# Full build-time unrolling of every engine's runtime loops, in the graph front end with its LSTM phases and in the attention back end

A Trainium2 kernel in raw Bass, reviewed for correctness before it was run.

## The reference

~~~python
import numpy as np
import jax
import jax.numpy as jnp
def _softmax(x, axis=-1):
    return jax.nn.softmax(x, axis=axis)
def _gelu(x):
    return jax.nn.gelu(x, approximate=True)
def _silu(x):
    return jax.nn.silu(x)
def _sigmoid(x):
    return jax.nn.sigmoid(x)
def _layernorm(x, axis=-1, eps=1e-05):
    m = jnp.mean(x, axis=axis, keepdims=True)
    v = jnp.var(x, axis=axis, keepdims=True)
    return (x - m) / jnp.sqrt(v + eps)
def _scatter_add(tgt, idx, src, axis=0):
    return tgt.at[idx].add(src)
def _segment_sum(src, seg, n):
    return jax.ops.segment_sum(src, seg, n)
kernel_name = 'mk_adj_resnorm_d2_adj_r2_71ba31'
def setup_inputs(seed: int=0):
    np.random.seed(seed)
    _w = jnp.asarray
    def _rec_inputs():
        import jax
        import jax.numpy as jnp
        _gk = jax.random.key(seed)
        x = -0.000125 + 0.9999 * jax.random.normal(jax.random.fold_in(_gk, 1), (128, 128, 128), jnp.float32)
        _w = (1.0 + jnp.arange(128, dtype=jnp.float32)) ** (-0.5)
        _w = _w / _w.mean()
        _pij = jnp.clip(0.0625 * _w[:, None] * _w[None, :], 0.0, 1.0)
        _a = jax.random.uniform(jax.random.fold_in(_gk, 2), (128, 128)) < _pij
        _a = jnp.logical_or(_a, jnp.swapaxes(_a, -1, -2))
        _a = jnp.logical_or(_a, jnp.eye(128, dtype=bool))
        _af = _a.astype(jnp.float32)
        _af = _af * jax.random.uniform(jax.random.fold_in(_gk, 3), (128, 128), jnp.float32, 0.05, 0.000488281)
        adj = _af
        return (x, adj)
    x, adj = _rec_inputs()
    def _L0_gnn_setup():
        import jax, jax.numpy as jnp
        import numpy as np
        B, T, D, H = (64, 1024, 128, 128)
        MAX_SKIP = 4
        def _lstm_last(Wih, Whh, bih, bhh, xs):
            N, _, Hd = xs.shape
            bias = bih + bhh
            def step(carry, x_t):
                h, c = carry
                g = x_t @ Wih.T + h @ Whh.T + bias
                i, f, gg, o = jnp.split(g, 4, axis=-1)
                c = jax.nn.sigmoid(f) * c + jax.nn.sigmoid(i) * jnp.tanh(gg)
                h = jax.nn.sigmoid(o) * jnp.tanh(c)
                return ((h, c), None)
            init = (jnp.zeros((N, Hd), xs.dtype), jnp.zeros((N, Hd), xs.dtype))
            (h_last, _), _ = jax.lax.scan(step, init, jnp.swapaxes(xs, 0, 1))
            return h_last
        key = jax.random.key(seed)
        ks = jax.random.split(key, 8)
        s = 0.05
        x = jax.random.normal(ks[0], (B, T, D), jnp.float32)
        adj = jax.random.uniform(ks[1], (T, T), jnp.float32) / T
        Wg0 = jax.random.normal(ks[2], (D, H), jnp.float32) * s
        bg0 = jnp.zeros((H,), jnp.float32)
        Wg1 = jax.random.normal(ks[3], (H, H), jnp.float32) * s
        bg1 = jnp.zeros((H,), jnp.float32)
        Wih = jax.random.normal(ks[4], (MAX_SKIP, 4 * H, H), jnp.float32) * s
        Whh = jax.random.normal(ks[5], (MAX_SKIP, 4 * H, H), jnp.float32) * s
        bih = jax.random.normal(ks[6], (MAX_SKIP, 4 * H), jnp.float32) * s
        bhh = jax.random.normal(ks[7], (MAX_SKIP, 4 * H), jnp.float32) * s
        return dict(x=x, adj=adj, Wg0=Wg0, bg0=bg0, Wg1=Wg1, bg1=bg1, Wih=Wih, Whh=Whh, bih=bih, bhh=bhh)
    _L0_gnn_all = _L0_gnn_setup()
    _L0_gnn_in = {k: v for k, v in _L0_gnn_all.items() if k in ('Wg0', 'bg0', 'Wg1', 'bg1', 'Wih', 'Whh', 'bih', 'bhh')}
    del _L0_gnn_all
    def _L1_gnn_setup():
        import jax, jax.numpy as jnp
        import numpy as np
        BT, N, D, HEADS, E = (512, 64, 128, 4, 256)
        LRELU_SLOPE = 0.2
        EPS = 1e-08
        key = jax.random.key(seed)
        ks = jax.random.split(key, 8)
        d = D
        return {'H': jax.random.normal(ks[0], (BT, N, d), jnp.float32), 'W_lin': jax.random.normal(ks[1], (d, d), jnp.float32) / np.sqrt(d).astype(np.float32), 'W_val': jax.random.normal(ks[2], (d, d), jnp.float32) / np.sqrt(d).astype(np.float32), 'a': jax.random.normal(ks[3], (HEADS, d // HEADS), jnp.float32), 'W_out': jax.random.normal(ks[4], (d, d), jnp.float32) / np.sqrt(d).astype(np.float32), 'A0': jax.random.uniform(ks[5], (N, N), jnp.float32), 'src': jax.random.randint(ks[6], (E,), 0, N, jnp.int32), 'dst': jax.random.randint(ks[7], (E,), 0, N, jnp.int32)}
    _L1_gnn_all = _L1_gnn_setup()
    _L1_gnn_in = {k: v for k, v in _L1_gnn_all.items() if k in ('W_lin', 'W_val', 'a', 'W_out', 'src', 'dst')}
    del _L1_gnn_all
    return {'x': x, 'adj': adj, 'L0_gnn_Wg0': _L0_gnn_in['Wg0'], 'L0_gnn_bg0': _L0_gnn_in['bg0'], 'L0_gnn_Wg1': _L0_gnn_in['Wg1'], 'L0_gnn_bg1': _L0_gnn_in['bg1'], 'L0_gnn_Wih': _L0_gnn_in['Wih'], 'L0_gnn_Whh': _L0_gnn_in['Whh'], 'L0_gnn_bih': _L0_gnn_in['bih'], 'L0_gnn_bhh': _L0_gnn_in['bhh'], 'L1_gnn_W_lin': _L1_gnn_in['W_lin'], 'L1_gnn_W_val': _L1_gnn_in['W_val'], 'L1_gnn_a': _L1_gnn_in['a'], 'L1_gnn_W_out': _L1_gnn_in['W_out'], 'L1_gnn_src': _L1_gnn_in['src'], 'L1_gnn_dst': _L1_gnn_in['dst']}
def reference(x, adj, L0_gnn_Wg0, L0_gnn_bg0, L0_gnn_Wg1, L0_gnn_bg1, L0_gnn_Wih, L0_gnn_Whh, L0_gnn_bih, L0_gnn_bhh, L1_gnn_W_lin, L1_gnn_W_val, L1_gnn_a, L1_gnn_W_out, L1_gnn_src, L1_gnn_dst):
    import jax
    import jax.numpy as jnp
    def _L0_gnn_ref(x, adj, Wg0, bg0, Wg1, bg1, Wih, Whh, bih, bhh):
        import jax, jax.numpy as jnp
        import numpy as np
        B, T, D, H = (64, 1024, 128, 128)
        MAX_SKIP = 4
        def _lstm_last(Wih, Whh, bih, bhh, xs):
            N, _, Hd = xs.shape
            bias = bih + bhh
            def step(carry, x_t):
                h, c = carry
                g = x_t @ Wih.T + h @ Whh.T + bias
                i, f, gg, o = jnp.split(g, 4, axis=-1)
                c = jax.nn.sigmoid(f) * c + jax.nn.sigmoid(i) * jnp.tanh(gg)
                h = jax.nn.sigmoid(o) * jnp.tanh(c)
                return ((h, c), None)
            init = (jnp.zeros((N, Hd), xs.dtype), jnp.zeros((N, Hd), xs.dtype))
            (h_last, _), _ = jax.lax.scan(step, init, jnp.swapaxes(xs, 0, 1))
            return h_last
        h = jax.nn.relu(jnp.einsum('ts,bsh->bth', adj, x @ Wg0 + bg0))
        h = jax.nn.relu(jnp.einsum('ts,bsh->bth', adj, h @ Wg1 + bg1))
        Bv, Tv, Hd = h.shape
        for p in range(1, MAX_SKIP + 1):
            nw = Tv // p
            wins = h[:, :nw * p, :].reshape(Bv * nw, p, Hd)
            last = _lstm_last(Wih[p - 1], Whh[p - 1], bih[p - 1], bhh[p - 1], wins)
            idx = jnp.arange(nw) * p + (p - 1)
            h = h.at[:, idx, :].set(last.reshape(Bv, nw, Hd))
        return h
    def _L1_gnn_ref(H, W_lin, W_val, a, W_out, A0, src, dst):
        import jax, jax.numpy as jnp
        import numpy as np
        BT, N, D, HEADS, E = (512, 64, 128, 4, 256)
        LRELU_SLOPE = 0.2
        EPS = 1e-08
        bt, n, d = H.shape
        h, dh = a.shape
        Xq = (H @ W_lin.T).reshape(bt, n, h, dh)
        Xv = (H @ W_val.T).reshape(bt, n, h, dh)
        Qs = Xq[:, src]
        Kt = Xq[:, dst]
        e = jnp.einsum('behd,hd->beh', jax.nn.leaky_relu(Qs + Kt, LRELU_SLOPE), a)
        e = e + jnp.log(A0[src, dst] + EPS)[None, :, None]
        e_t = e.transpose(1, 0, 2)
        m = jax.ops.segment_max(e_t, src, num_segments=n)
        ex = jnp.exp(e_t - m[src])
        denom = jax.ops.segment_sum(ex, src, num_segments=n)
        attn = ex / denom[src]
        Vt = Xv[:, dst].transpose(1, 0, 2, 3)
        Y = jax.ops.segment_sum(attn[..., None] * Vt, src, num_segments=n)
        Y = Y.transpose(1, 0, 2, 3).reshape(bt, n, d)
        return Y @ W_out.T
    x = _layernorm(x + _L0_gnn_ref(x, adj, L0_gnn_Wg0, L0_gnn_bg0, L0_gnn_Wg1, L0_gnn_bg1, L0_gnn_Wih, L0_gnn_Whh, L0_gnn_bih, L0_gnn_bhh), axis=-1)
    x = _layernorm(x + _L1_gnn_ref(x, L1_gnn_W_lin, L1_gnn_W_val, L1_gnn_a, L1_gnn_W_out, adj, L1_gnn_src, L1_gnn_dst), axis=-1)
    return x
_drawn_inputs = setup_inputs
def setup_inputs(seed=0):
    import zlib
    import numpy as np
    out = dict(_drawn_inputs(seed))
    spreads = {'L0_gnn_bg0': (0.0, 0.8), 'L0_gnn_bg1': (0.0, 0.8)}
    factors = {'L0_gnn_Wg0': 8.0, 'L0_gnn_Wg1': 8.0, 'L0_gnn_Wih': 6.443, 'L0_gnn_Whh': 8.0}
    for name, (base, spread) in spreads.items():
        noise = np.random.default_rng([zlib.crc32(name.encode()), seed]).standard_normal(out[name].shape)
        drawn = base * np.exp(spread * noise) if base else spread * noise
        out[name] = jnp.asarray(drawn.astype(out[name].dtype))
    for name, factor in factors.items():
        out[name] = (out[name] * factor).astype(out[name].dtype)
    return out
~~~

## The kernel before

This version passed the check below.

Parts that the change does not touch are left out, as marked.

~~~python
from contextlib import ExitStack
import concourse.bass as bass
from concourse import mybir
from concourse.alu_op_type import AluOpType as ALU
F32 = mybir.dt.float32
F32R = mybir.dt.float32r
I32 = mybir.dt.int32
ACT = mybir.ActivationFunctionType
P = 128
BANK = 512
SKIPS = 4
GATES = 4
I, F, G, O = range(GATES)
LN_EPS = 1e-5
LOG_EPS = 1e-8
SLOPE = 0.2
FLT_MAX = 3.4028234e38
BT = 4
GNN_SLOTS = 4
def loop(engine, first, end):
    return engine.bass.Fori(first, end, engines=(engine.engine,), hint_back_edge=True)
class LstmPhase:
    def __init__(self, p, batches, pairs, n_batch, items_before, f_before, tiles_before):
        self.p, self.batches, self.pairs = p, batches, pairs
        self.windows = P // p
        self.width = batches * self.windows
        self.iters = n_batch // (batches * 2 * pairs)
        self.per_iter = 2 * p * pairs
        self.f_per_iter = 2 * (p - 1) * pairs
        self.items_before, self.f_before = items_before, f_before
        self.tiles_per_iter = 2 * pairs
        self.tiles_before = tiles_before
        self.tiles_after = tiles_before + self.iters * self.tiles_per_iter
        self.items_after = items_before + self.iters * self.per_iter
        self.f_after = f_before + self.iters * self.f_per_iter
    def body(self):
        forgets = 0
        for pair in range(self.pairs):
            for t in range(self.p):
                for s in range(2):
                    forgets += t > 0
                    yield 2 * pair + s, t, 2 * (pair * self.p + t) + s, forgets
def lstm_phases(n_batch):
    phases, items, forgets, tiles = [], 0, 0, 0
    for p, batches, pairs in ((1, 4, 4), (2, 8, 2), (3, 8, 2), (4, 16, 2)):
        phases.append(LstmPhase(p, batches, pairs, n_batch, items, forgets, tiles))
        items, forgets, tiles = phases[-1].items_after, phases[-1].f_after, phases[-1].tiles_after
    return phases
def front(nc, hT_hi, hT_lo, ident, adj_sb, psum, x, adj, Wg0, bg0, Wg1, bg1, Wih, Whh, bih, bhh):
    B = x.shape[0]
# ... lines 51 to 53 left out
    TW = BT * P
    DEG_LO, BIAS_LO = 32, 64
    RANKS = BIAS_LO + 1
    with ExitStack() as ctx:
        def sb(name, shape, dt=F32):
            return ctx.enter_context(nc.sbuf_tensor(name, shape, dt))
        def sem(name):
            return ctx.enter_context(nc.semaphore(name))
# ... lines 62 to 110 left out
        CREDIT = 2
        hi_bt = hT_hi[:, :].rearrange("p (n t b) -> p n t b", t=P, b=BT)
        lo_bt = hT_lo[:, :].rearrange("p (n t b) -> p n t b", t=P, b=BT)
        def by_batch(block):
            return block.rearrange("p (t b) -> p b t", b=BT)
        def batches_of(flat):
            return flat.rearrange("p (b t) -> p b t", b=BT)
        def windows_at(ph, view, it, tile, t):
            blocks = ph.batches // BT
            first = (it * (2 * ph.pairs) + tile) * blocks
            return view[:, bass.ds(first, blocks), t:t + (ph.windows - 1) * ph.p + 1:ph.p, :]
        def as_windows(ph, flat):
            return flat.rearrange("p (n w b) -> p n w b", n=ph.batches // BT, b=BT)
        W_BANKS = 4
        def w_bank(k):
            return 4 + k % W_BANKS
        block = ctx.enter_context(nc.Block())
        @block.sync
        def _(sp):
            sp.dma_start(adj_sb[:, :], adj).then_inc(adj_loaded, 16)
            sp.dma_start(wg0[:, :], Wg0).then_inc(gnn_w_loaded, 16)
            sp.dma_start(wg1, Wg1).then_inc(gnn_w_loaded, 16)
            for b in range(BT):
                sp.dma_start(bg0_raw[:, b, :], bg0.rearrange("(a h) -> a h", a=1).broadcast_to([RANKS, P])).then_inc(gnn_w_loaded, 16)
            sp.dma_start(bg1_raw, bg1.rearrange("(a h) -> a h", a=1).broadcast_to([RANKS, P])).then_inc(gnn_w_loaded, 16)
            sp.dma_start(b_raw[:, 0, :], bih.rearrange("s (g h) -> (s g) h", g=GATES)).then_inc(b_loaded, 16)
            sp.dma_start(b_raw[:, 1, :], bhh.rearrange("s (g h) -> (s g) h", g=GATES)).then_inc(b_loaded, 16)
            for s in range(GNN_SLOTS):
                sp.dma_start(x_tile[s], x[s * BT:(s + 1) * BT].rearrange("b t d -> t b d")).then_inc(x_loaded[s], 16)
            with loop(sp, 0, gnn_iters - 1) as it:
                for s in range(GNN_SLOTS):
                    sp.wait_ge(ax_psum, it * GNN_SLOTS + s + 1)
                    src = x[bass.ds((it * GNN_SLOTS + GNN_SLOTS + s) * BT, BT)]
                    sp.dma_start(x_tile[s], src.rearrange("b t d -> t b d")).then_inc(x_loaded[s], 16)
        @block.gpsimd
        def _(pool):
            pool.memset(ident[:, :], 0.0).then_inc(ident_zero, 1)
            pool.wait_ge(ident_zero, 1)
            pool.affine_select(out=ident[:, :], in_=ident[:, :], compare_op=ALU.not_equal, fill=1.0, base=0,
                               pattern=[[-1, P]], channel_multiplier=1).then_inc(ident_ready, 1)
            for p in range(SKIPS):
                pool.dma_start(w_raw[:, p, 0], Wih[p].rearrange("(g h) d -> h g d", g=GATES)).then_inc(w_loaded[p][0], 16)
            for ph in phases:
                with loop(pool, 0, ph.iters) as it:
                    for tile, t, k, forgets in ph.body():
                        if t == ph.p - 1:
                            pool.wait_ge(h_hi, it * ph.per_iter + (ph.items_before + k + 1))
                            hi, lo = windows_at(ph, hi_bt, it, tile, t), windows_at(ph, lo_bt, it, tile, t)
                            pool.tensor_tensor(lo, as_windows(ph, h_full[k % 2][:, 0:ph.width]), hi.bitcast(F32),
                                               ALU.subtract).then_inc(tiles_done, 1)
        @block.tensor
        def _(pe):
            pe.wait_ge(adj_loaded, 16)
# ... lines 164 to 166 left out
            pe.wait_ge(ones_ready, 1)
            pe.matmul(psum[0:RANKS, 1, 0:P], ones[:, :], adjT[:, :], start=True, stop=True).then_inc(deg_psum, 1)
            for k in range(2 * SKIPS):
                p, j = k // 2, k % 2
                pe.wait_ge(w_loaded[p][j], 16)
                if k >= W_BANKS:
                    pe.wait_ge(w_lo_ready, k - W_BANKS + 1)
                for g in range(GATES):
                    mm = pe.transpose(psum[:, w_bank(k), g * P:(g + 1) * P], w_raw[:, p, j, g, :], ident[:, :])
                mm.then_inc(w_psum, 1)
            pe.wait_ge(b_summed, 1)
            n = SKIPS * GATES
            pe.transpose(psum[:, 3, 0:n], b_sum[:, :], ident[0:n, 0:n]).then_inc(b_psum, 1)
            pe.wait_ge(gnn_w_loaded, 16 * (3 + BT))
            with loop(pe, 0, gnn_iters) as it:
                for s in range(GNN_SLOTS):
                    pe.wait_ge(x_loaded[s], it * 16 + 16)
                    if s == 2:
                        pe.wait_ge(w_lo_ready, 2 * SKIPS)
                    for b in range(BT):
                        mm = pe.matmul(psum[:, 2 * s, b * P:(b + 1) * P], x_tile[s][:, b, :], adjT[:, :], start=True, stop=True)
                    mm.then_inc(ax_psum, 1)
                pe.wait_ge(bias_rows_ready, 1)
                pe.wait_ge(b_ready, 1)
                for s in range(GNN_SLOTS):
                    out = psum[:, 2 * s + 1, :]
                    pe.wait_ge(h2_done, it * GNN_SLOTS + s + 1)
                    pe.matmul(out, deg_rows[:, 0, :], bg0_rows[:, :, :], start=True, stop=False, skip_group_check=True)
                    pe.wait_ge(axT_ready, it * GNN_SLOTS + s + 1)
                    for b in range(BT):
                        mm = pe.matmul(out[:, b * P:(b + 1) * P], axT[s][:, b * P:(b + 1) * P], wg0[:, :], start=False,
                                       stop=(b == BT - 1), skip_group_check=True)
                    mm.then_inc(h1_psum, 1)
                for s in range(GNN_SLOTS):
                    pe.wait_ge(h1_ready, it * GNN_SLOTS + s + 1)
                    for b in range(BT):
                        mm = pe.matmul(psum[:, 2 * s, b * P:(b + 1) * P], h1[s][:, b, :], adjT[:, :], start=True, stop=True)
                    mm.then_inc(ah_psum, 1)
                pe.wait_ge(wg1_ready, 1)
                for s in range(GNN_SLOTS):
                    out = psum[:, 2 * s + 1, :]
                    pe.matmul(out, bg1_rows[:, :], deg_rows[:, :, :], start=True, stop=False)
                    pe.wait_ge(ahT_ready, it * GNN_SLOTS + s + 1)
                    cols = bass.ds(it * (GNN_SLOTS * TW) + s * TW, TW)
                    pe.matmul(out, wg1_hi[:, :], hT_hi[:, cols], start=False, stop=False)
                    pe.matmul(out, wg1_hi[:, :], hT_lo[:, cols], start=False, stop=False)
                    pe.matmul(out, wg1_lo[:, :], hT_hi[:, cols], start=False, stop=True).then_inc(h2_psum, 1)
            pe.wait_ge(h2_done, tiles + GNN_SLOTS)
            for ph in phases:
                with loop(pe, 0, ph.iters) as it:
                    def from_input(tile, t, k):
                        n = it * ph.per_iter + (ph.items_before + k)
                        pe.wait_ge(gates_read, n + (CREDIT - 1))
                        if t == 0 and ph.p > 1:
                            last = phases[ph.p - 2]
                            per_tile = ph.batches // last.batches
                            pe.wait_ge(tiles_done, it * (ph.tiles_per_iter * per_tile)
                                       + (last.tiles_before + (tile + 1) * per_tile + CREDIT))
                        xh, xl = windows_at(ph, hi_bt, it, tile, t), windows_at(ph, lo_bt, it, tile, t)
                        for g in ((I, G, O) if t == 0 else (F, I, G, O)):
                            out = psum[:, 4 * (k % 2) + g, 0:ph.width]
                            wh, wl = w_hi[:, ph.p - 1, 0, g, :], w_lo[:, ph.p - 1, 0, g, :]
                            pe.matmul(out, wh, xh, start=True, stop=False)
                            pe.matmul(out, wh, xl, start=False, stop=False)
                            mm = pe.matmul(out, wl, xh, start=False, stop=(t == 0))
                            if t == 0:
                                mm.then_inc(gate_psum[g], 1)
                    def from_state(k, forgets):
# ... lines 235 to 238 left out
                        for g in (F, I, G, O):
# ... lines 240 to 243 left out
                            if g == F:
                                pe.wait_ge(h_done, it * ph.f_per_iter + (ph.f_before + forgets))
                            pe.matmul(out, wh, hl, start=False, stop=True).then_inc(gate_psum[g], 1)
                    for tile, t, k, forgets in ph.body():
                        from_input(tile, t, k)
                        if t > 0:
                            from_state(k, forgets)
        @block.scalar
        def _(act):
            for p in range(SKIPS):
                act.dma_start(w_raw[:, p, 1], Whh[p].rearrange("(g h) d -> h g d", g=GATES)).then_inc(w_loaded[p][1], 16)
            for k in range(2 * SKIPS):
                p, j = k // 2, k % 2
                act.wait_ge(w_psum, k + 1)
                act.activation(w_hi[:, p, j], psum[:, w_bank(k), :].rearrange("p (g h) -> p g h", g=GATES),
                               ACT.Copy).then_inc(w_hi_ready, 1)
            with loop(act, 0, gnn_iters) as it:
                for s in range(GNN_SLOTS):
                    act.wait_ge(ax_psum, it * GNN_SLOTS + s + 1)
                    act.activation(axT[s], psum[:, 2 * s, :], ACT.Copy).then_inc(axT_ready, 1)
                for s in range(GNN_SLOTS):
                    act.wait_ge(ah_psum, it * GNN_SLOTS + s + 1)
                    cols = bass.ds(it * (GNN_SLOTS * TW) + s * TW, TW)
                    act.activation(hT_hi[:, cols], psum[:, 2 * s, :], ACT.Copy).then_inc(ahT_hi, 1)
                for s in range(GNN_SLOTS):
                    act.wait_ge(h2_psum, it * GNN_SLOTS + s + 1)
                    cols = bass.ds((it * GNN_SLOTS + s) * TW, TW)
                    act.activation(by_batch(hT_hi[:, cols]), batches_of(psum[:, 2 * s + 1, :]), ACT.Relu).then_inc(h2_hi, 1)
            act.wait_ge(b_ready, 1)
            act.wait_ge(h1_ready, tiles)
            for ph in phases:
                with loop(act, 0, ph.iters) as it:
                    def tanh_of(k):
                        n = it * ph.per_iter + (ph.items_before + k)
                        act.wait_ge(c_ready, n + 1)
                        act.activation(tanh_c[k % 2][:, 0:ph.width], cell[k % 2][:, 0:ph.width], ACT.Tanh).then_inc(tanh_ready, 1)
                    pending = None
                    for tile, t, k, forgets in ph.body():
                        n = it * ph.per_iter + (ph.items_before + k)
                        nf = it * ph.f_per_iter + (ph.f_before + forgets)
                        s = k % 2
                        for g in ((I, G, O) if t == 0 else (F, I, G, O)):
                            act.wait_ge(gate_psum[g], nf if g == F else n + 1)
                            if g == O:
                                act.wait_ge(h_mul, n + (CREDIT - 1))
                            b = (ph.p - 1) * GATES + g
                            op = act.activation(gate[s][g][:, 0:ph.width], psum[:, 4 * s + g, 0:ph.width],
                                                ACT.Tanh if g == G else ACT.Sigmoid, bias=bias[:, b:b + 1])
                            if g == F:
                                op.then_inc(f_ready, 1)
                            elif g == G:
                                op.then_inc(ig_ready, 1)
                            elif g == O:
                                op.then_inc(gates_read, 1)
                            if pending is not None:
                                tanh_of(pending)
                                pending = None
                        if k + 1 < ph.per_iter and (k + 1) % (2 * ph.p) < 2:
                            pending = k
                        else:
                            tanh_of(k)
        @block.vector
        def _(dve):
# ... lines 307 to 339 left out
            op.then_inc(bias_hi, 1)
            dve.wait_ge(bias_hi, 1)
            lo = slice(BIAS_LO, BIAS_LO + 1)
            for rows, raw in ((bg0_rows, bg0_raw), (bg1_rows, bg1_raw)):
                op = dve.tensor_tensor(rows[lo], raw[lo], rows[lo].bitcast(F32), ALU.subtract)
            op.then_inc(bias_rows_ready, 1)
            dve.tensor_copy(wg1_hi[:, :], wg1).then_inc(wg1_cut, 1)
            dve.wait_ge(wg1_cut, 1)
            dve.tensor_tensor(wg1_lo[:, :], wg1, wg1_hi[:, :].bitcast(F32), ALU.subtract).then_inc(wg1_ready, 1)
            with loop(dve, 0, gnn_iters) as it:
                for s in range(GNN_SLOTS):
                    dve.wait_ge(h1_psum, it * GNN_SLOTS + s + 1)
                    dve.tensor_scalar(h1[s], psum[:, 2 * s + 1, :].rearrange("p (b h) -> p b h", b=BT), 0.0, None,
                                      ALU.max).then_inc(h1_ready, 1)
                for s in range(GNN_SLOTS):
                    dve.wait_ge(ahT_hi, it * GNN_SLOTS + s + 1)
                    cols = bass.ds(it * (GNN_SLOTS * TW) + s * TW, TW)
                    dve.tensor_tensor(hT_lo[:, cols], psum[:, 2 * s, :], hT_hi[:, cols].bitcast(F32),
                                      ALU.subtract).then_inc(ahT_ready, 1)
                for s in range(GNN_SLOTS):
                    dve.wait_ge(h2_hi, it * GNN_SLOTS + s + 1)
                    cols = bass.ds(it * (GNN_SLOTS * TW) + s * TW, TW)
                    dve.scalar_tensor_tensor(out=by_batch(hT_lo[:, cols]), in0=batches_of(psum[:, 2 * s + 1, :]), scalar=0.0,
                                             in1=by_batch(hT_hi[:, cols].bitcast(F32)), op0=ALU.max,
                                             op1=ALU.subtract).then_inc(h2_done, 1)
            for ph in phases:
                with loop(dve, 0, ph.iters) as it:
                    def place(tile, t, k):
                        if t == ph.p - 1:
                            return (windows_at(ph, hi_bt, it, tile, t), windows_at(ph, lo_bt, it, tile, t),
                                    as_windows(ph, h_full[k % 2][:, 0:ph.width]))
                        return hs_hi[:, k % 2, 0:ph.width], hs_lo[:, k % 2, 0:ph.width], h_full[k % 2][:, 0:ph.width]
                    def split(tile, t, k, forgets):
                        n = it * ph.per_iter + (ph.items_before + k)
                        hi, lo, full = place(tile, t, k)
                        dve.wait_ge(h_mul, n + (CREDIT + 1))
                        dve.tensor_copy(hi, full).then_inc(h_hi, 1)
                        if t < ph.p - 1:
                            dve.wait_ge(h_hi, n + 1)
                            dve.tensor_tensor(lo, full, hi.bitcast(F32), ALU.subtract).then_inc(h_done, 1)
                    before = None
                    for tile, t, k, forgets in ph.body():
                        n = it * ph.per_iter + (ph.items_before + k)
# ... lines 383 to 388 left out
                        dve.wait_ge(ig_ready, n + 1)
                        i_g = c if t == 0 else in_gate[:, 0:ph.width]
                        op = dve.tensor_tensor(i_g, gate[s][I][:, 0:ph.width], gate[s][G][:, 0:ph.width], ALU.mult)
                        if t == 0:
                            op.then_inc(c_ready, 1)
                        else:
                            op.then_inc(ig_done, 1)
                            dve.wait_ge(fc_done, nf)
# ... lines 397 to 412 left out
def back(nc, hT_hi, hT_lo, ident, adj_sb, psum, x, W_lin, W_val, a, W_out, src, dst, out):
    B = x.shape[0]
    tiles = B // BT
    TW = BT * P
    HEADS, DH = a.shape
    E = src.shape[0]
    EC = E // P
    GROUP = P // HEADS
    groups = B // GROUP
    pairs = GROUP // BT // 2
    GT = 2 * pairs
    KEPT = 2 * pairs + 1
# ... lines 425 to 430 left out
    with ExitStack() as ctx:
        def sb(name, shape, dt=F32):
            return ctx.enter_context(nc.sbuf_tensor(name, shape, dt))
        def sem(name):
            return ctx.enter_context(nc.semaphore(name))
# ... lines 436 to 471 left out
        START = 12
# ... lines 473 to 476 left out
        PAIR_ROWS = 2 * BT * HEADS
        A_COL = PAIR_ROWS - HEADS
# ... lines 479 to 488 left out
        SECOND = 2
# ... lines 490 to 509 left out
        S = {n: sem("b_" + n) for n in names.split()}
        x_loaded = [sem(f"b_x_loaded{s}") for s in range(2)]
        stored = [sem(f"b_stored{s}") for s in range(2)]
        CREDIT = 2
        T_BANK, QV_BANK, Z_BANK, SCORE_BANK = 0, 2, 4, 6
        VG_BANK, YT_BANK, O_BANK = 0, 4, 6
        ATTN_BANK = Z_BANK
        SUB = ALU.subtract
        block = ctx.enter_context(nc.Block())
        hi_t = hT_hi[:, :].rearrange("p (b d) -> p b d", d=P)
        lo_t = hT_lo[:, :].rearrange("p (b d) -> p b d", d=P)
        def softmax_rows(g):
            held = x1T[:, :, :].rearrange("p s w -> p (s w)")[:, 0:3 * E].rearrange("p (n e) -> p n e", n=3) if g == groups - 1 else row_bcd
            return held[:, 0, :], held[:, 1, :], held[:, 2, :]
        score_banks = psum[:, SCORE_BANK:SCORE_BANK + 2, :].rearrange("p k c -> p (k c)")
        def tile_of(g, j, s):
            return g * GT + s + 2 * j
        def steps(engine, last):
            with loop(engine, 0, pairs - 1) as j:
                yield j, False
            yield pairs - 1, last
        @block.sync
        def _(sp):
            for s in range(2):
                sp.dma_start(x_res[:, s], x[s * BT:(s + 1) * BT].rearrange("b t d -> t b d")).then_inc(x_loaded[s], 16)
            for j, e in enumerate((src, dst)):
                sp.dma_start(edge_row_i[:, j, :], e.rearrange("(a e) -> a e", a=1).broadcast_to([P, E])).then_inc(S["rows_loaded"], 16)
            for j, w in enumerate((W_lin, W_val, W_out)):
                sp.dma_start(w_nat[:, j, :], w).then_inc(S["w_loaded"], 16)
            with loop(sp, 0, tiles // 2 - 1) as it:
                for s in range(2):
                    sp.wait_ge(S["y_done"], 2 * it + s + 1)
                    sp.dma_start(x_res[:, s], x[bass.ds((2 * it + 2 + s) * BT, BT)].rearrange("b t d -> t b d")).then_inc(x_loaded[s], 16)
        @block.gpsimd
        def _(pool):
            pool.memset(a_wide[:, :], 0.0).then_inc(S["a_zero"], 1)
            pool.iota(count_i[:, :], pattern=[[1, E]], base=0, channel_multiplier=0).then_inc(S["iota_done"], 1)
            pool.iota(index_i[:, :], pattern=[[P, EC]], base=0, channel_multiplier=1).then_inc(S["iota_done"], 1)
            def norm_factors(s, ready, var_sem, rstd_sem, shift_sem, k, credit=0):
                pool.wait_ge(ready, k + 1)
                if credit:
                    pool.wait_ge(S["out_ready"], k + (credit - 1))
                pool.tensor_tensor(var_eps[:, s, :], moments[:, s, :, 1], eps[:, :], ALU.add).then_inc(var_sem, 1)
                pool.tensor_tensor(minus_mean[:, s, :], zero[:, :], moments[:, s, :, 0], SUB)
                pool.wait_ge(var_sem, k + 1)
                pool.tensor_tensor(rstd[:, s, :], var_eps[:, s, :], minus_half[:, :], ALU.pow).then_inc(rstd_sem, 1)
                pool.wait_ge(rstd_sem, k + (credit + 1))
                pool.tensor_tensor(shift[:, s, :], minus_mean[:, s, :], rstd[:, s, :], ALU.mult).then_inc(shift_sem, 1)
            def sum_parts(k):
                for s in range(2):
                    pool.wait_ge(S["t_psum"], k + s + 1)
                    cols = bass.ds((k + s) * TW, TW)
                    by_batch = [part[:, cols].bitcast(F32).rearrange("p (t b) -> p b t", b=BT) for part in (hT_hi, hT_lo)]
                    pool.tensor_tensor(hsum[:, s], by_batch[0], by_batch[1], ALU.add).then_inc(S["hsum_ready"], 1)
            def factors(k):
                for s in range(2):
                    norm_factors(s, S["moments_done"], S["var_done"], S["rstd_done"], S["shift_done"], k + s)
            def mix_factors(g, j):
                for s in range(2):
                    norm_factors(SECOND + s, S["moments2_done"], S["var2_done"], S["rstd2_done"], S["shift2_done"], tile_of(g, j, s), CREDIT)
            sum_parts(0)
            factors(0)
            for phase, g in phases:
                if phase == "edges":
                    ahead_pairs = pairs - (g == groups - 1)
                    if g >= 2:
                        factors(tile_of(g, 0, 2))
                    with loop(pool, 0 if g < 2 else 1, ahead_pairs) as j:
                        sum_parts(tile_of(g, j, 2))
                        factors(tile_of(g, j, 2))
                else:
                    with loop(pool, 0, pairs - 1) as j:
                        mix_factors(g, j)
                    if g < groups - 2:
                        pool.wait_ge(S["yt_psum"], (g + 1) * GT)
                        sum_parts(tile_of(g + 2, 0, 2))
                    mix_factors(g, pairs - 1)
        @block.tensor
        def _(pe):
            def turn_h(k, s):
                pe.wait_ge(S["hsum_ready"], k + 1)
# ... lines 591 to 706 left out
            for phase, g in phases:
# ... lines 708 to 719 left out
                else:
                    if g == groups - 1:
                        attention_by_edge(g)
                    started = min(g + 2, groups)
                    pe.wait_ge(S["xT_ready"], min(started * GT + 2, tiles))
                    pe.wait_ge(S["xv_ready"], 2 * started * GT + CREDIT)
                    pe.wait_ge(S["row_copied"], started)
# ... lines 727 to 732 left out
        def _(act):
            for j, e in enumerate((src, dst)):
                act.dma_start(edge_col_i[:, j, :], e.rearrange("(c p) -> p c", p=P), allow_slow_non_contiguous=True).then_inc(S["cols_loaded"], 16)
            act.wait_ge(S["a_zero"], 1)
            for h in range(HEADS):
                act.dma_start(a_wide[h * DH:(h + 1) * DH, A_COL + h:A_COL + h + 1], a[h].rearrange("(d o) -> d o", o=1),
                              allow_slow_non_contiguous=True).then_inc(S["a_loaded"], 16)
            def half_bank(h):
                return psum[:, QV_BANK + h, :].rearrange("p (b w) -> p b w", b=2)
            def query_and_value(k, h):
                act.wait_ge(S["qv_psum"], 2 * k + (h + 1))
                act.activation(xq_hi[:, h], half_bank(h)[:, :, 0:P], ACT.Copy)
                act.activation(hi_t[:, bass.ds(k * BT + 2 * h, 2), :], half_bank(h)[:, :, P:2 * P], ACT.Copy).then_inc(S["hi_ready"], 1)
            def slope_times(k, h):
                act.wait_ge(S["z_psum"], 2 * k + (h + 1))
# ... lines 748 to 767 left out
            def normalize_and_store(g, j):
# ... lines 769 to 773 left out
                for s in range(2):
# ... lines 775 to 777 left out
                    act.dma_start(out[bass.ds(k * BT, BT)].rearrange("b t d -> t b d"),
                                  x1_kept[:, bass.ds(j * (2 * BT) + first, BT), :]).then_inc(stored[s], 16)
            def edge_pair(g, j, last, mixed_before=None, softmax_of=-1):
                k = tile_of(g, j, 0)
                query_and_value(k, 0)
# ... lines 783 to 787 left out
                slope_times(k, 1)
                if mixed_before is not None:
                    normalize_and_store(mixed_before, pairs - 1)
                query_and_value(k + 1, 1)
                slope_times(k + 1, 0)
# ... lines 793 to 800 left out
                normalize_x1(s, s)
            act.wait_ge(S["eps_done"], 1)
            act.activation(log_adj[:, :], adj_edge[:, :], ACT.Ln).then_inc(S["log_done"], 1)
            for s in range(2):
                x1_turned(s, s)
            for phase, g in phases:
                if phase == "edges":
                    if g >= 2:
                        edge_pair(g, 0, False, g - 2)
                        with loop(act, 1, pairs - 1) as j:
                            edge_pair(g, j, False)
                    else:
                        with loop(act, 0, pairs - 1) as j:
                            edge_pair(g, j, False)
                    edge_pair(g, pairs - 1, g == groups - 1, None, g - 1)
                    act.wait_ge(S["edges_psum"], (g + 1) * pairs)
                    for j in range(pairs):
                        op = act.activation(rows[j * PAIR_ROWS:(j + 1) * PAIR_ROWS, :], score_banks[0:PAIR_ROWS, j * E:(j + 1) * E], ACT.Copy)
                    op.then_inc(S["row_copied"], 1)
                else:
                    if g == groups - 2:
                        exponentials(g + 1)
                    copy_yT(g, 0)
                    with loop(act, 0, pairs - 1) as j:
                        copy_yT(g, j + 1)
                        normalize_and_store(g, j)
                    if g >= groups - 2:
                        normalize_and_store(g, pairs - 1)
            for s in range(2):
                act.wait_ge(stored[s], 16 * (tiles // 2))
        @block.vector
        def _(dve):
            dve.memset(ones[:, :], 1.0).then_inc(S["ones_done"], 1)
# ... lines 834 to 859 left out
            def keep(k, s, place, mixed=0):
                if mixed:
                    dve.wait_ge(stored[s], mixed * (16 * pairs))
                dve.wait_ge(S["x1_done"], k + 1)
                dve.tensor_copy(place, y[:, s]).then_inc(S["x1_kept_ready"], 1)
# ... lines 865 to 878 left out
            for c in range(EC):
                for j in range(2):
                    dve.tensor_scalar(spread[:, j, c, :], ones[:, :], edge_col[:, c, j:j + 1], None, ALU.mult).then_inc(S["spreads"], 1)
            dve.wait_ge(S["key_done"], 2)
            for c in range(EC):
# ... lines 884 to 888 left out
            for c in range(EC):
                dve.tensor_scalar(permute[:, c, :], count[:, :], rank[:, c:c + 1], None, ALU.is_equal).then_inc(S["permutes"], 1)
            for s in range(2):
                residual(s, s, 16)
# ... lines 893 to 903 left out
            for j in range(2):
                dve.tensor_scalar(at_node[:, j, :], sorted_row[:, j, :], index[:, 0:1], None, ALU.is_equal).then_inc(S["onehots"], 1)
            for j, of_edge in enumerate((from_node, to_node)):
                for c in range(EC):
# ... lines 908 to 918 left out
            for sign, cap in ((row_a, cap_f), (rows, cap_b)):
                dve.tensor_scalar(cap[:, :], sign[:, :], FLT_MAX, None, ALU.mult).then_inc(S["caps"], 1)
            for s in range(2):
                keep(s, s, x1_kept[:, kept_from[0] * 2 * BT + s * BT:kept_from[0] * 2 * BT + (s + 1) * BT, :])
# ... lines 923 to 928 left out
            dve.wait_ge(S["adj_done"], EC)
            dve.tensor_scalar(adj_edge[:, :], rank[:, :], LOG_EPS, None, ALU.add).then_inc(S["eps_done"], 1)
            dve.wait_ge(S["log_done"], 1)
            for c in range(EC):
                dve.tensor_scalar(log_diag[:, c, :], ident[:, :], log_adj[:, c:c + 1], None, ALU.mult).then_inc(S["diag_done"], 1)
            def query_and_value_lo(k, h):
                dve.wait_ge(S["hi_ready"], 2 * k + (h + 1))
# ... lines 936 to 944 left out
            SOFTMAX_STEPS = 8
# ... lines 946 to 983 left out
            def mix_pair(g, j, last):
# ... lines 985 to 987 left out
                elif g == groups - 2:
                    for step in range(4, SOFTMAX_STEPS):
                        softmax(g + 1, step)
                first = [kept_from[g] * 2 * BT + s * BT for s in range(2)]
                for s in range(2):
                    k = tile_of(g, j, s)
                    place = x1_kept[:, bass.ds(j * (2 * BT) + first[s], BT), :]
                    dve.wait_ge(S["o_psum"], k + 1)
                    dve.tensor_tensor(place, psum[:, O_BANK + s, :].rearrange("p (b d) -> p b d", b=BT), place,
# ... lines 997 to 999 left out
                for s in range(2):
# ... lines 1001 to 1003 left out
                    dve.memset(start[:, START - 2:START - 1], 0.0)
                    stats_of(s, lambda b: x1_kept[:, bass.ds(j * (2 * BT) + (first[s] + b), 1), :].rearrange("p o d -> p (o d)"),
                             S["stats2_done"])
                    moments_of(s, SECOND + s, S["stats2_done"], S["moments2_done"], k)
            mixed = 0
            for phase, g in phases:
                if phase == "edges":
                    if g == 1:
                        dve.wait_ge(S["log_psum"], 1)
                        dve.tensor_copy(log_row[:, :], psum[:, ATTN_BANK, 0:E]).then_inc(S["log_ready"], 1)
                        dve.wait_ge(S["log_ready"], 1)
                    for j, last in steps(dve, g == groups - 1):
                        k, ahead = tile_of(g, j, 0), tile_of(g, j, 2)
                        over = isinstance(j, int)
                        if not last:
                            at = kept_from[g + 1] * 2 * BT if over else j * (2 * BT) + (kept_from[g] + 1) * 2 * BT
                        x_count = (j + 1) * 16 + (g * pairs * 16 + 16)
                        def before(*of_steps):
                            if over and g > 0:
                                for step in of_steps:
                                    softmax(g - 1, step)
                        if not last:
                            residual(ahead, 0, x_count)
# ... lines 1027 to 1065 left out
def program(nc, x, adj, Wg0, bg0, Wg1, bg1, Wih, Whh, bih, bhh, W_lin, W_val, a, W_out, src, dst, out):
    B = x.shape[0]
    with ExitStack() as ctx:
        hT_hi = ctx.enter_context(nc.sbuf_tensor("hT_hi", [P, B * P], F32R))
        hT_lo = ctx.enter_context(nc.sbuf_tensor("hT_lo", [P, B * P], F32R))
        ident = ctx.enter_context(nc.sbuf_tensor("ident", [P, P], F32))
        adj_sb = ctx.enter_context(nc.sbuf_tensor("adj_sb", [P, P], F32))
        psum = ctx.enter_context(nc.psum_tensor("psum", [P, 8, BANK], F32))
        front(nc, hT_hi, hT_lo, ident, adj_sb, psum, x, adj, Wg0, bg0, Wg1, bg1, Wih, Whh, bih, bhh)
        back(nc, hT_hi, hT_lo, ident, adj_sb, psum, x, W_lin, W_val, a, W_out, src, dst, out)
_INPUTS = ("x", "adj", "L0_gnn_Wg0", "L0_gnn_bg0", "L0_gnn_Wg1", "L0_gnn_bg1", "L0_gnn_Wih", "L0_gnn_Whh", "L0_gnn_bih",
           "L0_gnn_bhh", "L1_gnn_W_lin", "L1_gnn_W_val", "L1_gnn_a", "L1_gnn_W_out", "L1_gnn_src", "L1_gnn_dst")
def kernel(**inputs):
# ... lines 1079 to 1083 left out
    for name in _INPUTS:
        array = np.ascontiguousarray(inputs[name])
        arrays[name] = array
        args.append(nc.dram_tensor(name, array.shape, mybir.dt.from_np(array.dtype), kind="ExternalInput").ap())
    args.append(nc.dram_tensor("out", arrays["x"].shape, F32, kind="ExternalOutput").ap())
# ... lines 1089 to 1091 left out
~~~

## The change

Each engine's program used single-engine runtime loops with a register as the trip counter. This version emits every trip as straight-line code, using `for ... in range(...)` with the same bounds. Semaphore targets, tile addresses and DMA offsets become constants, and branches and register arithmetic disappear. The vector engine's test for the peeled last pair used to ask whether `j` was a Python integer, so it now compares `j` with `pairs - 1`.

~~~diff
--- before.py
+++ after.py
@@ -17,9 +17,9 @@
 FLT_MAX = 3.4028234e38
 BT = 4
 GNN_SLOTS = 4
 def loop(engine, first, end):
-    return engine.bass.Fori(first, end, engines=(engine.engine,), hint_back_edge=True)
+    return None
 class LstmPhase:
     def __init__(self, p, batches, pairs, n_batch, items_before, f_before, tiles_before):
         self.p, self.batches, self.pairs = p, batches, pairs
         self.windows = P // p
@@ -136,9 +136,9 @@
             sp.dma_start(b_raw[:, 0, :], bih.rearrange("s (g h) -> (s g) h", g=GATES)).then_inc(b_loaded, 16)
             sp.dma_start(b_raw[:, 1, :], bhh.rearrange("s (g h) -> (s g) h", g=GATES)).then_inc(b_loaded, 16)
             for s in range(GNN_SLOTS):
                 sp.dma_start(x_tile[s], x[s * BT:(s + 1) * BT].rearrange("b t d -> t b d")).then_inc(x_loaded[s], 16)
-            with loop(sp, 0, gnn_iters - 1) as it:
+            for it in range(0, gnn_iters - 1):
                 for s in range(GNN_SLOTS):
                     sp.wait_ge(ax_psum, it * GNN_SLOTS + s + 1)
                     src = x[bass.ds((it * GNN_SLOTS + GNN_SLOTS + s) * BT, BT)]
                     sp.dma_start(x_tile[s], src.rearrange("b t d -> t b d")).then_inc(x_loaded[s], 16)
@@ -150,9 +150,9 @@
                                pattern=[[-1, P]], channel_multiplier=1).then_inc(ident_ready, 1)
             for p in range(SKIPS):
                 pool.dma_start(w_raw[:, p, 0], Wih[p].rearrange("(g h) d -> h g d", g=GATES)).then_inc(w_loaded[p][0], 16)
             for ph in phases:
-                with loop(pool, 0, ph.iters) as it:
+                for it in range(0, ph.iters):
                     for tile, t, k, forgets in ph.body():
                         if t == ph.p - 1:
                             pool.wait_ge(h_hi, it * ph.per_iter + (ph.items_before + k + 1))
                             hi, lo = windows_at(ph, hi_bt, it, tile, t), windows_at(ph, lo_bt, it, tile, t)
@@ -177,9 +177,9 @@
             pe.wait_ge(b_summed, 1)
             n = SKIPS * GATES
             pe.transpose(psum[:, 3, 0:n], b_sum[:, :], ident[0:n, 0:n]).then_inc(b_psum, 1)
             pe.wait_ge(gnn_w_loaded, 16 * (3 + BT))
-            with loop(pe, 0, gnn_iters) as it:
+            for it in range(0, gnn_iters):
                 for s in range(GNN_SLOTS):
                     pe.wait_ge(x_loaded[s], it * 16 + 16)
                     if s == 2:
                         pe.wait_ge(w_lo_ready, 2 * SKIPS)
@@ -212,9 +212,9 @@
                     pe.matmul(out, wg1_hi[:, :], hT_lo[:, cols], start=False, stop=False)
                     pe.matmul(out, wg1_lo[:, :], hT_hi[:, cols], start=False, stop=True).then_inc(h2_psum, 1)
             pe.wait_ge(h2_done, tiles + GNN_SLOTS)
             for ph in phases:
-                with loop(pe, 0, ph.iters) as it:
+                for it in range(0, ph.iters):
                     def from_input(tile, t, k):
                         n = it * ph.per_iter + (ph.items_before + k)
                         pe.wait_ge(gates_read, n + (CREDIT - 1))
                         if t == 0 and ph.p > 1:
@@ -256,9 +256,9 @@
                 p, j = k // 2, k % 2
                 act.wait_ge(w_psum, k + 1)
                 act.activation(w_hi[:, p, j], psum[:, w_bank(k), :].rearrange("p (g h) -> p g h", g=GATES),
                                ACT.Copy).then_inc(w_hi_ready, 1)
-            with loop(act, 0, gnn_iters) as it:
+            for it in range(0, gnn_iters):
                 for s in range(GNN_SLOTS):
                     act.wait_ge(ax_psum, it * GNN_SLOTS + s + 1)
                     act.activation(axT[s], psum[:, 2 * s, :], ACT.Copy).then_inc(axT_ready, 1)
                 for s in range(GNN_SLOTS):
@@ -271,9 +271,9 @@
                     act.activation(by_batch(hT_hi[:, cols]), batches_of(psum[:, 2 * s + 1, :]), ACT.Relu).then_inc(h2_hi, 1)
             act.wait_ge(b_ready, 1)
             act.wait_ge(h1_ready, tiles)
             for ph in phases:
-                with loop(act, 0, ph.iters) as it:
+                for it in range(0, ph.iters):
                     def tanh_of(k):
                         n = it * ph.per_iter + (ph.items_before + k)
                         act.wait_ge(c_ready, n + 1)
                         act.activation(tanh_c[k % 2][:, 0:ph.width], cell[k % 2][:, 0:ph.width], ACT.Tanh).then_inc(tanh_ready, 1)
@@ -345,9 +345,9 @@
             op.then_inc(bias_rows_ready, 1)
             dve.tensor_copy(wg1_hi[:, :], wg1).then_inc(wg1_cut, 1)
             dve.wait_ge(wg1_cut, 1)
             dve.tensor_tensor(wg1_lo[:, :], wg1, wg1_hi[:, :].bitcast(F32), ALU.subtract).then_inc(wg1_ready, 1)
-            with loop(dve, 0, gnn_iters) as it:
+            for it in range(0, gnn_iters):
                 for s in range(GNN_SLOTS):
                     dve.wait_ge(h1_psum, it * GNN_SLOTS + s + 1)
                     dve.tensor_scalar(h1[s], psum[:, 2 * s + 1, :].rearrange("p (b h) -> p b h", b=BT), 0.0, None,
                                       ALU.max).then_inc(h1_ready, 1)
@@ -362,9 +362,9 @@
                     dve.scalar_tensor_tensor(out=by_batch(hT_lo[:, cols]), in0=batches_of(psum[:, 2 * s + 1, :]), scalar=0.0,
                                              in1=by_batch(hT_hi[:, cols].bitcast(F32)), op0=ALU.max,
                                              op1=ALU.subtract).then_inc(h2_done, 1)
             for ph in phases:
-                with loop(dve, 0, ph.iters) as it:
+                for it in range(0, ph.iters):
                     def place(tile, t, k):
                         if t == ph.p - 1:
                             return (windows_at(ph, hi_bt, it, tile, t), windows_at(ph, lo_bt, it, tile, t),
                                     as_windows(ph, h_full[k % 2][:, 0:ph.width]))
@@ -524,9 +524,9 @@
         score_banks = psum[:, SCORE_BANK:SCORE_BANK + 2, :].rearrange("p k c -> p (k c)")
         def tile_of(g, j, s):
             return g * GT + s + 2 * j
         def steps(engine, last):
-            with loop(engine, 0, pairs - 1) as j:
+            for j in range(0, pairs - 1):
                 yield j, False
             yield pairs - 1, last
         @block.sync
         def _(sp):
@@ -535,9 +535,9 @@
             for j, e in enumerate((src, dst)):
                 sp.dma_start(edge_row_i[:, j, :], e.rearrange("(a e) -> a e", a=1).broadcast_to([P, E])).then_inc(S["rows_loaded"], 16)
             for j, w in enumerate((W_lin, W_val, W_out)):
                 sp.dma_start(w_nat[:, j, :], w).then_inc(S["w_loaded"], 16)
-            with loop(sp, 0, tiles // 2 - 1) as it:
+            for it in range(0, tiles // 2 - 1):
                 for s in range(2):
                     sp.wait_ge(S["y_done"], 2 * it + s + 1)
                     sp.dma_start(x_res[:, s], x[bass.ds((2 * it + 2 + s) * BT, BT)].rearrange("b t d -> t b d")).then_inc(x_loaded[s], 16)
         @block.gpsimd
@@ -573,13 +573,13 @@
                 if phase == "edges":
                     ahead_pairs = pairs - (g == groups - 1)
                     if g >= 2:
                         factors(tile_of(g, 0, 2))
-                    with loop(pool, 0 if g < 2 else 1, ahead_pairs) as j:
+                    for j in range(0 if g < 2 else 1, ahead_pairs):
                         sum_parts(tile_of(g, j, 2))
                         factors(tile_of(g, j, 2))
                 else:
-                    with loop(pool, 0, pairs - 1) as j:
+                    for j in range(0, pairs - 1):
                         mix_factors(g, j)
                     if g < groups - 2:
                         pool.wait_ge(S["yt_psum"], (g + 1) * GT)
                         sum_parts(tile_of(g + 2, 0, 2))
@@ -806,12 +806,12 @@
             for phase, g in phases:
                 if phase == "edges":
                     if g >= 2:
                         edge_pair(g, 0, False, g - 2)
-                        with loop(act, 1, pairs - 1) as j:
+                        for j in range(1, pairs - 1):
                             edge_pair(g, j, False)
                     else:
-                        with loop(act, 0, pairs - 1) as j:
+                        for j in range(0, pairs - 1):
                             edge_pair(g, j, False)
                     edge_pair(g, pairs - 1, g == groups - 1, None, g - 1)
                     act.wait_ge(S["edges_psum"], (g + 1) * pairs)
                     for j in range(pairs):
@@ -820,9 +820,9 @@
                 else:
                     if g == groups - 2:
                         exponentials(g + 1)
                     copy_yT(g, 0)
-                    with loop(act, 0, pairs - 1) as j:
+                    for j in range(0, pairs - 1):
                         copy_yT(g, j + 1)
                         normalize_and_store(g, j)
                     if g >= groups - 2:
                         normalize_and_store(g, pairs - 1)
@@ -1013,9 +1013,9 @@
                         dve.tensor_copy(log_row[:, :], psum[:, ATTN_BANK, 0:E]).then_inc(S["log_ready"], 1)
                         dve.wait_ge(S["log_ready"], 1)
                     for j, last in steps(dve, g == groups - 1):
                         k, ahead = tile_of(g, j, 0), tile_of(g, j, 2)
-                        over = isinstance(j, int)
+                        over = j == pairs - 1
                         if not last:
                             at = kept_from[g + 1] * 2 * BT if over else j * (2 * BT) + (kept_from[g] + 1) * 2 * BT
                         x_count = (j + 1) * 16 + (g * pairs * 16 + 16)
                         def before(*of_steps):
~~~

## The check

The check is the build for the chip, then a run in the instruction-level simulator with its race detector on. The run must end, and the outputs must be finite and agree with the reference within bounds. The ways it can end:

A. it passes
B. a data race: two accesses to the same memory (SBUF, PSUM or DRAM) that nothing orders, a PSUM bank conflict among them
C. a semaphore race: a wait that different increments can meet, or an increment or clear that is not ordered with a wait and can change what the wait sees
D. deadlock or hang: instructions wait on each other for ever, whether the build finds the cycle, the simulator stops, or the run times out
E. NaN or inf turns up in an output or on the way
F. wrong values: finite, but they differ from the reference by more than the check allows
G. a read of memory that was never written or still holds another tile's data, or an access out of bounds
H. the build refuses the kernel: no space, an operand or instruction that the hardware rules do not allow, or a check of the builder such as low-precision accumulation
I. the chip stops the program with an error

## The review, before the run

With B = 128, `tiles` = 32, `gnn_iters` = 8, `pairs` = 4, `GT` = 8 and `groups` = 4. Instruction order on each engine should match the looped program, without branches and register work. The risk lies in code that depended on being traced once, or on `j` being a register.

**The `over` flag.** `steps` yielded a register for trips 0 to 2, then the integer 3. Now every `j` is an integer, so the old `isinstance(j, int)` would be true four times. Softmax steps would then repeat and `at` would select the next group's slots. `over = j == pairs - 1` gives False, False, False, True, as before. `last` is still passed explicitly, and the scalar engine passes `mixed_before` and `softmax_of` by argument. Both are safe.

**Leftover loops.** `loop` now returns None, so any remaining `with loop(...)` would fail during the build. All visible uses are converted, including the one inside `steps`. A use in omitted code would have needed changing, and would then appear in the diff.

**Closures and trace state.** `from_input`, `tanh_of`, `place` and `split` capture `it` and `ph`, but each is redefined and called within its own trip, so late binding does no harm. `pending = None` and `before = None` sit inside the trip body and still reset each trip. `pending` is always flushed, because the test `k + 1 < ph.per_iter` is false on the last item.

**LSTM counts.** The four phases run 4, 4, 4 and 2 trips of 8, 8, 12 and 16 items, which is 144 items. The largest `gates_read` wait is 143 + 1 = 144, against 144 increments plus 2 of credit. The tensor engine's `tiles_done` waits peak at 24 + 8 + 2 = 34 for p = 2, 12 + 32 + 4 + 2 = 50 for p = 3 and 8 + 48 + 8 + 2 = 66 for p = 4. Each equals the tiles of the earlier phases (32, 48, 64) plus 2 of credit. No wait falls to zero at the first item.

**DMA slots.** The front loads 4 + 7·4 = 32 tiles, and its last source is batches 124 to 127. Reloading `x_tile[s]` waits on `ax_psum` at `it * GNN_SLOTS + s + 1`. The back loads 2 + 15·2 = 32 tiles behind `y_done`, also ending at 127. Output stores per slot are 3+1, 3+1, 4 and 4 pairs, so 16·16 = 256, exactly the final `stored` wait.

**Pool in the back.** `sum_parts` runs 1 + 4 + 4 + (1+3) + (1+2) = 16 pairs, covering 32 tiles. `range(0 if g < 2 else 1, ahead_pairs)` keeps the peeled first pair for g ≥ 2.

**Static addressing.** Integer starts in `bass.ds` were already used by `sum_parts(0)` and by the peeled last pairs. `windows_at` now receives constant starts with the same shape, at most three free dimensions. Its last window stays inside the 128 time steps: p = 3 ends at index 2 + 41·3 = 125. Outputs in `hT_hi` and `hT_lo` remain float32r, and no new partial overlap of input and output appears.

**Ordering lost with branches.** The Trainium skill's VectorE page lists a loop's branch among things the sequencer handles alone, so the back edge should not have been a data fence. Same-engine dependencies carry real waits, for example `dve.wait_ge(h_hi, n + 1)` before the subtraction and `pool.wait_ge(rstd_sem, ...)` before `shift`. PSUM banks alternate under the same `gates_read` and `h2_done` waits.

**Size and numerics.** The tensor engine's LSTM part is about 72·9 + 72·24 ≈ 2,400 matmuls. That may cost instruction fetch time but uses no SBUF, PSUM or extra semaphores. Arithmetic and its order are unchanged.

**Least trusted place.** The omitted bodies that consume `steps`, on the tensor engine and in `mix_pair`, deserve the least trust. Another test of whether `j` is an integer there would duplicate softmax or attention work. The visible `elif g == groups - 2` in `mix_pair` fits a first arm driven by `last`, which stays correct.

Chances: A 0.84, B 0.04, C 0.02, D 0.03, E 0.01, F 0.02, G 0.01, H 0.03, I 0.00.

Forecast: A.

## The result

The version passed the check. It also gave the right result on a Trainium2 chip.

## An earlier try

An earlier version of this change was refused by the build:

~~~text
IndexError: list index out of range
  line 1089, in kernel: program(nc, *args)
  line 1075, in program: back(nc, hT_hi, hT_lo, ident, adj_sb, psum, x, W_lin, W_val, a, W_out, src, dst, out)
  line 831, in back: @block.vector
  line 1019, in _: at = kept_from[g + 1] * 2 * BT if over else j * (2 * BT) + (kept_from[g] + 1) * 2 * BT
~~~

From that version to this one:

~~~diff
--- before.py
+++ after.py
@@ -1008,19 +1008,19 @@
             mixed = 0
             for phase, g in phases:
                 if phase == "edges":
                     if g == 1:
                         dve.wait_ge(S["log_psum"], 1)
                         dve.tensor_copy(log_row[:, :], psum[:, ATTN_BANK, 0:E]).then_inc(S["log_ready"], 1)
                         dve.wait_ge(S["log_ready"], 1)
                     for j, last in steps(dve, g == groups - 1):
                         k, ahead = tile_of(g, j, 0), tile_of(g, j, 2)
-                        over = isinstance(j, int)
+                        over = j == pairs - 1
                         if not last:
                             at = kept_from[g + 1] * 2 * BT if over else j * (2 * BT) + (kept_from[g] + 1) * 2 * BT
                         x_count = (j + 1) * 16 + (g * pairs * 16 + 16)
                         def before(*of_steps):
                             if over and g > 0:
                                 for step in of_steps:
                                     softmax(g - 1, step)
                         if not last:
                             residual(ahead, 0, x_count)
~~~

## Which parts matter

Each of these was run through the same check:

- the change without its part at lines 21 to 140 (from `return engine.bass.Fori(first, end, engines=(engine.engine,), hint_bac`) of the kernel before: passed the check

## Why

The change keeps each engine's instruction sequence, apart from branches and register work, and turns register trip counters into integers. The full version passed the check and gave the right result on a chip. The places below are some where that equivalence could have broken.

**The last-pair test.** `steps` used to yield a register for `j` = 0, 1, 2 and then the integer 3, so `isinstance(j, int)` meant "the peeled last pair". With `for j in range(0, pairs - 1):` every `j` is an integer and the old test is true on all four trips. The earlier try kept the old test, and the build stopped at `at = kept_from[g + 1] * 2 * BT if over else ...` with `IndexError: list index out of range`.

The counts locate that failure. `mix_pair` reads `kept_from[g]` for g up to 3, so the list has at least four entries. In the edge phase of g = 3, trip `j` = 0 has `last` False, so `if not last:` does not skip the lookup, and a true `over` asks for `kept_from[4]`. In g = 0 to 2 the lookup stays in range, so nothing there would have raised. The wrong slot for `at`, and from g = 1 the `softmax(g - 1, step)` calls repeated on the earlier trips, would have been traced silently. What those alone would do was not run.

The repair `over = j == pairs - 1` gives False, False, False, True. It is the only difference between the refused version and the passing one, so it decides the result.

**Loops left behind.** `loop` now returns None, so a `with loop(...)` that is still traced would raise during the build. The full version built, so none is left on a traced path, unprinted lines included.

**One engine still looping.** The run without the part at lines 21 to 140 kept `engine.bass.Fori(...)` and the front sync loop, with the other loops unrolled. It passed. The front loads are ordered by `sp.wait_ge(ax_psum, it * GNN_SLOTS + s + 1)`, whose value is the same from a register or a constant. That part is therefore neither needed for the pass nor harmful to it.

**State at trace time.** A body that was traced once is now traced on every trip, so Python state inside it matters. `pending = None` and `before = None` stand inside the trip body. `forgets = 0` stands inside `ph.body()`, which is called anew each trip. `it * ph.f_per_iter + (ph.f_before + forgets)` therefore still adds the trip's share exactly once. A counter carried over trips would have counted it twice and set waits too high.

**Buffers that alternate.** LSTM items use `k % 2`, and `per_iter` is 8, 8, 12 and 16. All are even, so slots keep alternating across trips. `pe.wait_ge(gates_read, n + (CREDIT - 1))` still guards reuse of the gate banks, and the largest target is 144.

**Peeled trips.** `range(1, pairs - 1)` runs trips 1 and 2 for g ≥ 2, between the explicit first and last `edge_pair`. Starting at 0 would have repeated pair 0.

**What is not settled.** Apart from the earlier try, which lacked the new `over` line, and the run without the part at lines 21 to 140, no run omits any other hunk, so the remaining conversions are supported together and not one by one. The bodies of `softmax`, `mix_pair` and the tensor engine's back-end steps are left out or only partly printed, and their agreement rests on the passing run. No timing was shown.

## On a chip

The result states that this version also gave the right result on a Trainium2 chip, which closes correctness for that run. A simulator pass does not settle the cost of fetching long straight-line code: the Trainium skill's page "Advanced Engine Details and Errata" gives most engines an instruction cache of two lines of 256 instructions. Whether unrolling is faster or slower here was not shown.

## The review in hindsight

The forecast of A was right, and the deciding step was the paragraph on `over`. It saw that `isinstance(j, int)` had depended on `j` being a register and checked the replacement trip by trip: "False, False, False, True, as before".

That paragraph did not follow the old test to the failure that stops the build. It predicted repeated softmax work and wrong slots, but in group 3, trip `j` = 0, `last` is False and `kept_from[g + 1]` runs off the list. The earlier try shows the build stopping there. This does not affect the forecast.

One argument was weak. The review said that a `with loop(...)` in omitted code "would then appear in the diff". That holds only if it had been converted; a forgotten one lies in untouched lines and appears nowhere. The build closed that doubt, not the diff.

## What to carry to other kernels

When runtime loops are unrolled at build time, search for code that asks what kind of value the trip counter is. A test such as `isinstance(j, int)` may mark a peeled trip and becomes true everywhere; compare with the trip number instead. Evaluate such a flag for every trip of every group, the last group included, because a wrong flag can trace silently in earlier groups. Making the old loop helper return None helps, because any traced `with` that still uses it then fails during the build.
